# Four-direction selective-scan image block followed by eight-head attention

A Trainium2 kernel in raw Bass, and a series of changes to it. Each change is traced through the code, then its result is given.

Each engine runs its own loop over the images and is ordered against the others by counted semaphores. For each of four directions, 6 groups of 12 scan steps run. In each step TensorE broadcasts rows into PSUM banks 0 to 3, ScalarE forms the decay, VectorE multiplies and scans, and GpSimd multiplies by `c_rep`; once per three steps TensorE sums the states into banks 4 and 5. VectorE evacuates those sums into `y_acc`, which the sync queue stores to DRAM. After a layer norm and projections, attention computes scores from bf16 split parts, exponentials on ScalarE, and value sums with a ones column for the denominators, and adds the projected result to `xres`.

## The inputs

The reference program's inputs, by name, type and shape:

~~~text
x: float32 [8, 96, 48, 48]
L0_conv_in_proj_w: float32 [384, 96]
L0_conv_conv_w: float32 [192, 1, 3, 3]
L0_conv_conv_b: float32 [192]
L0_conv_x_proj_w: float32 [4, 44, 192]
L0_conv_dt_w: float32 [4, 192, 12]
L0_conv_dt_b: float32 [4, 192]
L0_conv_A_logs: float32 [768, 16]
L0_conv_Ds: float32 [768]
L0_conv_ln_w: float32 [192]
L0_conv_ln_b: float32 [192]
L0_conv_out_proj_w: float32 [96, 192]
L1_conv_w_qkv: float32 [288, 96]
L1_conv_w_dw: float32 [288, 1, 3, 3]
L1_conv_w_proj: float32 [96, 96]
~~~

## The kernel

This version passes the check below. Parts that the changes do not touch are left out, as marked.

~~~python
from contextlib import ExitStack
import concourse.bass as bass
from concourse import mybir
F32 = mybir.dt.float32
BF16 = mybir.dt.bfloat16
ALU = mybir.AluOpType
ACT = mybir.ActivationFunctionType
C, H, W = 96, 48, 48
L = H * W
DI, DA, DB = 192, 128, 64
K, N, R = 4, 16, 12
PC = 384
NPC = L // PC
SC = 2 * PC
NG = DI // 32
TG = 4
SPT = L // SC
SPG = TG * SPT
QL = L // 4
HQ = QL // 2
HEADS, HD = 8, 12
HG = 4
MB = L // 128
TERMS = 9
KS_ORDER = (0, 2, 1, 3)
SCALE = float(HD) ** -0.5
GN_EPS, LN_EPS, NORM_EPS = 1e-5, 1e-5, 1e-12
PADW = W + 2
PADL = (H + 2) * PADW
LN_EXP_TABLES = "natural_log_exp_and_others"
DVE_CHAIN, ACT_CHAIN = 95, 2
class Chain:
    def __init__(self, engine, sem, b, count):
        self.engine, self.sem, self.base, self.count, self.n = engine, sem, b * count, count, 0
    def mark(self, ins):
        ins.then_inc(self.sem, 1)
        self.n += 1
        return self.n
    def wait(self, n=None):
        self.engine.wait_ge(self.sem, self.base + (self.n if n is None else n))
    def link(self, ins):
        self.mark(ins)
        self.wait()
    def end(self):
        assert self.n == self.count, (self.n, self.count)
def build(nc, NB, a, out):
    ctx = ExitStack()
    with ctx:
        def sb(name, shape, dt=F32):
            return ctx.enter_context(nc.sbuf_tensor(name, shape, dt))
        def sem(name):
            return ctx.enter_context(nc.semaphore(name))
# ... lines 53 to 94 left out
        P_OF = (DA, DB)
# ... lines 96 to 114 left out
        nrt = [work[0:C, 3 * L + (2 + i) * PC:3 * L + (3 + i) * PC] for i in range(2)]
        k_parts = em[:, :].bitcast(BF16)[0:TERMS * HD, :].rearrange("p (h l) -> p h l", h=HG)
        q_parts = [slots[0:TERMS * HD, s * HG * PC:(s + 1) * HG * PC].rearrange("p (h l) -> p h l", h=HG)
                   for s in range(2)]
        probs = [parts_in[:, (4 + i) * PC:(5 + i) * PC] for i in range(8)]
        v_cols = y_acc[:, 0:MB * HEADS * 13].rearrange("p (m d) -> p m d", d=13)
        ATT = MB * HEADS * 13
        att_o, att_r, att_n = (y_acc[:, ATT + i * PC:ATT + (i + 1) * PC] for i in range(3))
        ps = ctx.enter_context(nc.psum_tensor("ps", [128, 8, 512], F32))
        bc_dram = nc.dram_tensor("bc_scratch", [128, L], F32).ap()
        part_dram = [nc.dram_tensor(f"part_scratch{q}", [NG, 3, 32, L], BF16).ap() for q in range(2)]
        y_dram = nc.dram_tensor("y_scratch", [2, DI, L], F32).ap()
        qk_dram = nc.dram_tensor("qk_scratch", [2, 3, C, L], BF16).ap()
        names = """w_loaded const_set eps_set skip_summed x_loaded gn_stat gn_mean gn_dev gn_var gn_std xn_ready
            inp_mm inp_ev pads_zero conv_done u_ready xd_mm xd_ev bc_stored rep_loaded
            dt_mm dt_ev dt_max sp_ln delta_ready s1_ready r1_ready s2_ready s3_ready
            dbc ubc da_ready b_ready h_ready hc_ready hc_used y_ev y_stored y_loaded y_summed
            ln_mean ln_cent ln_sq ln_var ln_std z_mm z_act g_ready o_mm o_ev
            qkv_mm qkv_ev qkv_zero qkv_conv n_sq n_ss n_rt n_mul a_s1 a_r1 a_s2 a_s3 a_stored
            v_tr v_ev v_ones pv_zero ks_loaded s_done exp_done pv_done o_copied den_done on_ready pj_done
            xo_done out_stored dve_chain act_chain""".split()
        s = {n: sem(n) for n in names}
        passed = {e.engine: sem(f"passed_{n}") for n, e in (("act", nc.scalar), ("dve", nc.vector),
                                                            ("pool", nc.gpsimd), ("sp", nc.sync))}
        part_stored = [sem(f"part_stored{q}") for q in range(2)]
        st_loaded = [sem(f"st_loaded{i}") for i in range(2)]
        qs_loaded = [sem(f"qs_loaded{i}") for i in range(2)]
        def piece(c):
            return slice(c * PC, (c + 1) * PC)
        def bank(i, p=128, n=PC):
            return ps[0:p, i, 0:n]
        def square(ap):
            return ap.rearrange("p (h w) -> p h w", w=W)
        def swapped(ap):
            return ap.rearrange("p (h w) -> p w h", w=W)
        def window(pad, tap):
            dy, dx = divmod(tap, 3)
            return pad.rearrange("p (h w) -> p h w", w=PADW)[:, dy:dy + H, dx:dx + W]
        def pad_rows(pad, c):
            rows = PC // W
            return pad.rearrange("p (h w) -> p h w", w=PADW)[:, 1 + c * rows:1 + (c + 1) * rows, 1:1 + W]
        loads = [(in_proj, "in_projT"), (taps[0], "taps_a"), (taps[1], "taps_b"),
                 (conv_bias[0], "conv_b_a"), (conv_bias[1], "conv_b_b"), (xdt[0], "xdt_a"), (xdt[1], "xdt_b"),
                 (xbc[0], "xbc_a"), (xbc[1], "xbc_b"), (dt_proj, "dt_projT"), (dt_bias[0], "dt_b_a"),
                 (dt_bias[1], "dt_b_b"), (a_cols, "a_logs"), (skip[0], "ds_a"), (skip[1], "ds_b"),
                 (ln_w[0], "ln_w_a"), (ln_w[1], "ln_w_b"), (ln_b[0], "ln_b_a"), (ln_b[1], "ln_b_b"),
                 (out_proj[0], "out_proj_a"), (out_proj[1], "out_proj_b"), (qkv_w, "qkv_wT"),
                 (qkv_taps, "qkv_taps"), (proj_w, "proj_wT"), (pick_channel, "pick_channel"),
                 (sum_states, "sum_states"), (group_mean, "group_mean"), (mean192, "mean192"),
                 (head_ones, "head_ones"), (ident, "ident"), (pick_den, "pick_den")]
        W_LOADED = 16 * len(loads)
        def apart(engine):
            engine.sem_inc(passed[engine.engine], 1)
        block = ctx.enter_context(nc.Block())
        @block.sync
        def _(sp):
            for dst, name in loads:
                sp.dma_start(dst[:, :], a[name]).then_inc(s["w_loaded"], 16)
            def load_parts(kidx, g, slot):
                for q in range(2):
                    src = part_dram[q].rearrange("g s d l -> g (s d) l")
                    sp.dma_start(st[slot][q], src[bass.ds(g, 1), :, :].rearrange("g p l -> (g p) l"))\
                      .then_inc(st_loaded[slot], 16)
            def scan_prep(b, kk):
                kidx, k = b * K + kk, KS_ORDER[kk]
                sp.wait_ge(s["bc_stored"], 16 * (b + 1))
                apart(sp)
                sp.wait_ge(s["hc_ready"], kidx * NG * SPG)
                for j, dst in enumerate((b_rep, c_rep)):
                    row = bc_dram[32 * k + N * j:32 * k + N * (j + 1), :]
                    sp.dma_start(dst, bass.AP(row.tensor, row.offset, [[0, 8], [L, N], [1, L]]))\
                      .then_inc(s["rep_loaded"], 16)
                for t in range(2):
                    for q in range(2):
                        sp.wait_ge(s["s3_ready"], kidx * 4 + 2 * t + q + 1)
                        for r in range(3):
                            dst = part_dram[q][4 * t:4 * t + P_OF[t] // 32, r, :, :]
                            sp.dma_start(dst, parts[q][r][0:P_OF[t], :]).then_inc(part_stored[q], 16)
            def scan(b, kk):
                kidx = b * K + kk
                for q in range(2):
                    sp.wait_ge(part_stored[q], 96 * (kidx + 1))
                for g in range(2):
                    load_parts(kidx, g, g)
                with sp.Fori(1, NG // 2) as pair:
                    g = pair * 2
                    for j in range(2):
                        sp.wait_ge(s["ubc"], kidx * (NG * SPG) + g * SPG + (j - 1) * SPG)
                        apart(sp)
                        load_parts(kidx, g + j, j)
                if kk % 2:
                    sp.wait_ge(s["y_ev"], (kidx + 1) * NG)
                    for j in range(4):
                        dst = y_dram[kk // 2, :, j * QL:(j + 1) * QL].rearrange("(g d) r -> d g r", d=32)
                        src = y_acc[32 * j:32 * j + 32, :].rearrange("p (g r) -> p g r", r=QL)
                        sp.dma_start(dst, src).then_inc(s["y_stored"], 16)
            with sp.Fori(0, NB) as b:
                sp.wait_ge(s["out_stored"], b * 16)
                apart(sp)
                sp.dma_start(xres[:, :], a["x"][bass.ds(b, 1), :, :].rearrange("b c l -> (b c) l"))\
                  .then_inc(s["x_loaded"], 16)
                sp.wait_ge(s["xd_ev"], (b + 1) * NPC)
                sp.dma_start(bc_dram, bc_stage).then_inc(s["bc_stored"], 16)
                for kk in range(K):
                    scan_prep(b, kk)
                    scan(b, kk)
                sp.wait_ge(s["y_stored"], (b + 1) * 128)
                sp.dma_start(y[0], y_dram[0, 0:DA, :]).then_inc(s["y_loaded"], 16)
                sp.dma_start(y[1], y_dram[0, DA:DI, :]).then_inc(s["y_loaded"], 16)
                sp.dma_start(yt[0], y_dram[1, 0:DA, :]).then_inc(s["y_loaded"], 16)
                sp.dma_start(yt[1], y_dram[1, DA:DI, :]).then_inc(s["y_loaded"], 16)
                for t in range(2):
                    sp.wait_ge(s["a_s3"], b * 2 + t + 1)
                    for r in range(3):
                        sp.dma_start(qk_dram[t, r], parts[t][r][0:C, :]).then_inc(s["a_stored"], 16)
                sp.wait_ge(s["a_stored"], (b + 1) * 96)
                def load_q(hg, n, slot):
                    for t in range(TERMS):
                        src = qk_dram[0, t // 3, hg * HG * HD:(hg + 1) * HG * HD, :]\
                            .rearrange("(h d) l -> d h l", d=HD)[:, :, bass.ds(n * PC, PC)]
                        sp.dma_start(q_parts[slot][t * HD:(t + 1) * HD], src).then_inc(qs_loaded[slot], 16)
                for hg in range(2):
                    if hg:
                        sp.wait_ge(s["s_done"], (b * 2 + hg) * NPC * MB * HG)
                    for t in range(TERMS):
                        src = qk_dram[1, t % 3, hg * HG * HD:(hg + 1) * HG * HD, :]\
                            .rearrange("(h d) l -> d h l", d=HD)
                        sp.dma_start(k_parts[t * HD:(t + 1) * HD], src).then_inc(s["ks_loaded"], 16)
                    for n in range(2):
                        load_q(hg, n, n)
                    with sp.Fori(1, NPC // 2) as pair:
                        n = pair * 2
                        for j in range(2):
                            sp.wait_ge(s["s_done"], ((b * 2 + hg) * NPC + n + (j - 1)) * (MB * HG))
                            apart(sp)
                            load_q(hg, n + j, j)
                sp.wait_ge(s["xo_done"], (b + 1) * 2 * NPC)
                apart(sp)
                sp.dma_start(out[bass.ds(b, 1), :, :].rearrange("b c l -> (b c) l"), xres[:, :])\
                  .then_inc(s["out_stored"], 16)
            sp.wait_ge(s["out_stored"], NB * 16)
        @block.gpsimd
        def _(pool):
            def scan_step(kidx, g, i, c, cc, first):
                n = kidx * (NG * SPG) + g * SPG + (i * SPT + c)
                pool.wait_ge(s["h_ready"], n + 1)
                if c == 0 and not (first and i < 2):
                    pool.wait_ge(s["hc_used"], kidx * (NG * TG) + g * TG + (i - 1))
                cols = slice(cc * SC, (cc + 1) * SC)
                pool.tensor_tensor(hc[i % 2][:, cols], h_ring[(i * SPT + c) % 2], c_rep[:, cols], ALU.mult)\
                    .then_inc(s["hc_ready"], 1)
            with pool.Fori(0, NB) as b:
                pool.wait_ge(s["out_stored"], b * 16)
                apart(pool)
                pool.memset(pads[0], 0.0)
                pool.memset(pads[1], 0.0).then_inc(s["pads_zero"], 1)
                for kk in range(K):
                    kidx = b * K + kk
                    def chunk(c):
                        return SPT - 1 - c if KS_ORDER[kk] >= 2 else c
                    pool.wait_ge(s["rep_loaded"], 32 * (kidx + 1))
                    for i in range(TG):
                        for c in range(SPT):
                            scan_step(kidx, 0, i, c, chunk(c), True)
                    with pool.Fori(1, NG) as g:
                        for i in range(TG):
                            for c in range(SPT):
                                scan_step(kidx, g, i, c, chunk(c), False)
                pool.wait_ge(s["y_summed"], b + 1)
                apart(pool)
                for t in range(3):
                    ins = pool.memset(qkv_pads[t], 0.0)
                ins.then_inc(s["qkv_zero"], 1)
        @block.scalar
        def _(act):
            act.wait_ge(s["w_loaded"], W_LOADED)
            act.activation(a_cols[:, :], a_cols[:, :], ACT.Exp).then_inc(s["const_set"], 1)
            act.wait_ge(s["const_set"], 1)
            act.mul(a_cols[:, :], a_cols[:, :], -1.0).then_inc(s["const_set"], 1)
            act.wait_ge(s["const_set"], 2)
            act.wait_ge(s["eps_set"], 1)
            def group_std(b, t):
                act.wait_ge(s["gn_var"], b * 2 + t + 1)
                act.activation(gn[:, 2:3], ps[0:C, 6, 0:1], ACT.Sqrt, bias=gn_eps[0:C, :]).then_inc(s["gn_std"], 1)
            def scan_step(kidx, k, g, i, c, first):
                n = kidx * (NG * SPG) + g * SPG + (i * SPT + c)
                act.wait_ge(s["dbc"], n + 1)
                if not (first and i * SPT + c < 2):
                    act.wait_ge(s["h_ready"], n - 1)
                apart(act)
                act.activation(da_ring[(i * SPT + c) % 2].rearrange("p (a r) -> p a r", a=2), ps[:, 0:2, 0:PC],
                               ACT.Exp, scale=a_cols[:, bass.ds(g * TG + (k * NG * TG + i), 1)])\
                    .then_inc(s["da_ready"], 1)
            with act.Fori(0, NB) as b:
                chain = Chain(act, s["act_chain"], b, ACT_CHAIN)
                group_std(b, 0)
# ... lines 311 to 327 left out
                for kk in range(K):
                    kidx, k = b * K + kk, KS_ORDER[kk]
                    act.wait_ge(s["hc_used"], kidx * (NG * TG))
                    act.wait_ge(s["bc_stored"], 16 * (b + 1))
                    for t in range(2):
# ... lines 333 to 404 left out
                for t in range(2):
                    act.wait_ge(s["a_r1"], b * 2 + t + 1)
                    act.copy(parts[t][1][0:C, :], qkv[t]).then_inc(s["a_s2"], 1)
                def exps(hg, n, slot, first):
                    col = (b * 2 + hg) * NPC + n
                    for m in range(MB):
                        if not (first and m < 2):
                            act.wait_ge(s["pv_done"], col * MB + (m - 1))
                        for h in range(HG):
                            act.wait_ge(s["s_done"], col * (MB * HG) + (m * HG + h + 1))
                            act.activation(probs[(m % 2) * HG + h], bank(h), ACT.Exp, scale=SCALE)\
                                .then_inc(s["exp_done"], 1)
                for hg in range(2):
                    exps(hg, 0, 0, True)
                    with act.Fori(1, NPC) as n:
                        exps(hg, n, 0, False)
                chain.end()
        @block.vector
        def _(dve):
            dve.memset(gn_eps[:, :], GN_EPS).then_inc(s["eps_set"], 1)
# ... lines 425 to 427 left out
                   .then_inc(s["skip_summed"], 1)
            dve.wait_ge(s["skip_summed"], 2)
            def group_norm(b, t, chain):
                for c in range(NPC):
                    ins = dve.bn_stats(stats[:, 6 * c:6 * c + 6], xres[:, piece(c)])
                chain.link(ins)
                apart(dve)
                dve.bn_aggr(mv[:, :], stats[:, :]).then_inc(s["gn_stat"], 1)
                dve.wait_ge(s["gn_mean"], b * 2 + t + 1)
                chain.link(dve.tensor_copy(gn[:, 0:1], ps[0:C, 7, 0:1]))
                chain.link(dve.tensor_tensor(gn[:, 1:2], mv[:, 0:1], gn[:, 0:1], ALU.subtract))
                dve.scalar_tensor_tensor(out=gn[:, 3:4], in0=gn[:, 1:2], scalar=gn[:, 1:2], in1=mv[:, 1:2],
                                         op0=ALU.mult, op1=ALU.add).then_inc(s["gn_dev"], 1)
# ... lines 441 to 444 left out
            def conv(chain, jobs, done):
                marks = {}
                for tap in range(9):
                    for j, (dst, pad, w) in enumerate(jobs):
                        if tap == 0:
                            ins = dve.tensor_scalar(square(dst), window(pad, 0), w[:, 0:1], None, ALU.mult)
                        else:
                            chain.wait(marks[j])
                            ins = dve.scalar_tensor_tensor(out=square(dst), in0=window(pad, tap),
                                                           scalar=w[:, tap:tap + 1], in1=square(dst),
                                                           op0=ALU.mult, op1=ALU.add)
                        if tap == 8 and j == len(jobs) - 1:
                            ins.then_inc(s[done], 1)
                        else:
                            marks[j] = chain.mark(ins)
            def mult_b(kidx, g, n_in, cc, first):
                n = kidx * (NG * SPG) + g * SPG + n_in
                dve.wait_ge(s["ubc"], n + 1)
                if not (first and n_in < 3):
                    dve.wait_ge(s["h_ready"], n - 2)
                cols = slice(cc * SC, (cc + 1) * SC)
                dve.tensor_tensor(b_ring[n_in % 3].rearrange("p (a r) -> p a r", a=2), ps[:, 2:4, 0:PC],
                                  b_rep[:, cols].rearrange("p (a r) -> p a r", a=2), ALU.mult)\
                   .then_inc(s["b_ready"], 1)
            def scan_step(kidx, g, n_in, back, first):
                n = kidx * (NG * SPG) + g * SPG + n_in
                dve.wait_ge(s["da_ready"], n + 1)
                dve.wait_ge(s["b_ready"], n + 1)
                dve.wait_ge(s["h_ready"], n)
                if n_in % SPT:
                    prev = h_ring[(n_in + 1) % 2]
                    init = prev[:, 0:1] if back else prev[:, SC - 1:SC]
                else:
                    init = 0.0
                if not (first and n_in < 2):
                    dve.wait_ge(s["hc_ready"], n - 1)
                o, d0, d1 = h_ring[n_in % 2], da_ring[n_in % 2], b_ring[n_in % 3]
                if back:
                    o, d0, d1 = o[:, ::-1], d0[:, ::-1], d1[:, ::-1]
                dve.tensor_tensor_scan(o, d0, d1, init, ALU.mult, ALU.add).then_inc(s["h_ready"], 1)
            def y_evacuate(kidx, g, add):
                dve.wait_ge(s["hc_used"], (kidx * NG + g + 1) * TG)
                dst = y_acc[:, bass.ds(g * QL, QL)].rearrange("p (a r) -> p a r", a=2)
                src = ps[:, 4:6, 0:HQ]
                if add:
                    dve.tensor_tensor(dst, src, dst, ALU.add).then_inc(s["y_ev"], 1)
                else:
                    dve.tensor_copy(dst, src).then_inc(s["y_ev"], 1)
            with dve.Fori(0, NB) as b:
                chain = Chain(dve, s["dve_chain"], b, DVE_CHAIN)
# ... lines 495 to 498 left out
                for kk in range(K):
                    kidx, k = b * K + kk, KS_ORDER[kk]
                    back = k >= 2
                    for t in range(2):
# ... lines 503 to 520 left out
                            dve.wait_ge(s["s2_ready"], kidx * 4 + 2 * t + q + 1)
                            dve.tensor_tensor(parts[q][2][0:p, :], x, parts[q][1][0:p, :], ALU.subtract)\
                               .then_inc(s["s3_ready"], 1)
                    dve.wait_ge(s["rep_loaded"], 32 * (kidx + 1))
                    for q in range(2):
                        dve.wait_ge(part_stored[q], 96 * (kidx + 1))
                    if kk % 2 == 0:
                        dve.wait_ge(s["y_stored"], b * 128 + kk * 32)
                    def chunk(n_in):
                        return SPT - 1 - n_in % SPT if back else n_in % SPT
                    def group(g, first):
                        mult_b(kidx, g, 0, chunk(0), first)
                        for n_in in range(SPG):
                            if n_in + 1 < SPG:
                                mult_b(kidx, g, n_in + 1, chunk(n_in + 1), first)
                            scan_step(kidx, g, n_in, back, first)
                            if n_in == SPT + 1 and not first:
                                y_evacuate(kidx, g - 1, kk % 2)
                    group(0, True)
                    with dve.Fori(1, NG) as g:
                        group(g, False)
                    y_evacuate(kidx, NG - 1, kk % 2)
                dve.wait_ge(s["y_loaded"], 64 * (b + 1))
                marks = [chain.mark(dve.tensor_tensor(square(y[t]), square(y[t]), swapped(yt[t]), ALU.add))
                         for t in range(2)]
                for t in range(2):
                    chain.wait(marks[t])
                    ins = dve.scalar_tensor_tensor(out=y[t], in0=u[t], scalar=skip_sum[t][:, :], in1=y[t],
                                                   op0=ALU.mult, op1=ALU.add)
                ins.then_inc(s["y_summed"], 1)
                dve.wait_ge(s["y_summed"], b + 1)
                for c in range(NPC):
                    dve.wait_ge(s["ln_mean"], b * NPC + c + 1)
# ... lines 554 to 587 left out
                ins.then_inc(s["pv_zero"], 1)
                dve.memset(v_cols[:, :, HD:HD + 1], 1.0).then_inc(s["v_ones"], 1)
                n_all = 2 * NPC
                for n in range(n_all):
# ... lines 592 to 606 left out
                for j in range(5):
                    m0, m1 = 4 * j, min(4 * j + 4, MB)
                    dve.wait_ge(s["v_tr"], b * 5 + j + 1)
                    src = ps[:, 2 + j % 2, 0:(m1 - m0) * C].rearrange("p (m d) -> p m d", d=HD)
                    dve.tensor_copy(v_cols[:, m0 * HEADS:m1 * HEADS, 0:HD], src).then_inc(s["v_ev"], 1)
                def finish(hg, n, slot):
                    col = (b * 2 + hg) * NPC + n
                    dve.wait_ge(s["pv_done"], (col + 1) * MB)
                    dve.tensor_copy(att_o, bank(4)).then_inc(s["o_copied"], 1)
                    dve.wait_ge(s["den_done"], col + 1)
                    chain_r = dve.reciprocal(att_r, bank(6))
                    chain_r.then_inc(s["on_ready"], 1)
                    dve.wait_ge(s["on_ready"], col * 2 + 1)
                    dve.tensor_tensor(att_n, att_o, att_r, ALU.mult).then_inc(s["on_ready"], 1)
                    dve.wait_ge(s["pj_done"], col + 1)
                    x = xres[:, bass.ds(n * PC, PC)]
                    dve.tensor_tensor(x, x, bank(7, C), ALU.add).then_inc(s["xo_done"], 1)
# ... lines 624 to 628 left out
        def _(pe):
            pe.wait_ge(s["w_loaded"], W_LOADED)
            def group_stats(b, t):
                pe.wait_ge(s["gn_stat"], b * 2 + t + 1)
                pe.matmul(ps[0:C, 7, 0:1], group_mean[:, :], mv[:, 0:1], start=True, stop=True)\
                  .then_inc(s["gn_mean"], 1)
                pe.wait_ge(s["gn_dev"], b * 2 + t + 1)
                pe.matmul(ps[0:C, 6, 0:1], group_mean[:, :], gn[:, 3:4], start=True, stop=True)\
                  .then_inc(s["gn_var"], 1)
                pe.wait_ge(s["xn_ready"], b * 2 + t + 1)
            def broadcast(kidx, g, i, c, cc, slot):
                n = kidx * (NG * SPG) + g * SPG + (i * SPT + c)
                pick = pick_channel[:, i * 128:(i + 1) * 128]
                for q, (free, full) in enumerate((("da_ready", "dbc"), ("b_ready", "ubc"))):
                    pe.wait_ge(s[free], n)
                    for j in range(2):
                        col = cc * SC + j * PC
                        ins = pe.matmul(ps[:, 2 * q + j, 0:PC], pick, st[slot][q][:, col:col + PC],
                                        start=True, stop=True)
                    ins.then_inc(s[full], 1)
            def sum_tile(kidx, g, i):
                pe.wait_ge(s["hc_ready"], (kidx * (NG * TG) + g * TG + (i + 1)) * SPT)
                if i == 0:
                    pe.wait_ge(s["y_ev"], kidx * NG + g)
                for hh in range(2):
                    for j in range(4):
                        col = j * QL + hh * HQ
                        ins = pe.matmul(ps[32 * j:32 * j + 32, 4 + hh, 0:HQ], sum_states[:, 32 * i:32 * i + 32],
                                        hc[i % 2][:, col:col + HQ], start=(i == 0), stop=(i == TG - 1))
                ins.then_inc(s["hc_used"], 1)
            with pe.Fori(0, NB) as b:
                group_stats(b, 0)
# ... lines 661 to 677 left out
                for kk in range(K):
                    kidx, k = b * K + kk, KS_ORDER[kk]
                    for t in range(2):
                        for c in range(NPC):
# ... lines 682 to 687 left out
                    pe.wait_ge(s["dt_ev"], (kidx + 1) * 2 * NPC)
                    def chunk(c):
                        return SPT - 1 - c if k >= 2 else c
                    def group(g, first, slot):
                        pe.wait_ge(st_loaded[slot], kidx * (32 * NG // 2) + (g - slot) * 16 + 32)
                        for i in range(TG):
                            for c in range(SPT):
                                broadcast(kidx, g, i, c, chunk(c), slot)
                            if i:
                                sum_tile(kidx, g, i - 1)
                            elif not first:
                                sum_tile(kidx, g - 1, TG - 1)
                    group(0, True, 0)
                    group(1, False, 1)
                    with pe.Fori(1, NG // 2) as pair:
                        g = pair * 2
                        group(g, False, 0)
                        group(g + 1, False, 1)
                    sum_tile(kidx, NG - 1, TG - 1)
                pe.wait_ge(s["y_summed"], b + 1)
                for c in range(NPC + 1):
                    if c < NPC:
                        if c >= 2:
                            pe.wait_ge(s["ln_cent"], b * NPC + c - 1)
                        pe.matmul(bank(c % 2), mean192[:, :], y[0][:, piece(c)], start=True, stop=False)
                        pe.matmul(bank(c % 2), mean192[0:DB, :], y[1][:, piece(c)], start=False, stop=True)\
                          .then_inc(s["ln_mean"], 1)
                    if c:
# ... lines 716 to 756 left out
                for j in range(5):
                    if j >= 2:
                        pe.wait_ge(s["v_ev"], b * 5 + j - 1)
                    for m in range(4 * j, min(4 * j + 4, MB)):
                        col = (m % 4) * C
                        ins = pe.transpose(ps[:, 2 + j % 2, col:col + C], qkv[2][:, m * 128:(m + 1) * 128],
# ... lines 763 to 767 left out
                pe.wait_ge(s["n_rt"], (b + 1) * n_all)
                def scores(hg, n, slot, m, first):
                    col = ((b * 2 + hg) * NPC + n) * (MB * HG) + m * HG
                    for h in range(HG):
                        if not (first and m == 0):
                            pe.wait_ge(s["exp_done"], col + (h - HG + 1))
                        pe.matmul(bank(h), k_parts[:, h, m * 128:(m + 1) * 128], q_parts[slot][:, h, :],
                                  start=True, stop=True).then_inc(s["s_done"], 1)
                def values(hg, n, m):
                    col = (b * 2 + hg) * NPC + n
                    pe.wait_ge(s["exp_done"], col * (MB * HG) + (m + 1) * HG)
                    if m == 0:
                        pe.wait_ge(s["o_copied"], col)
                    for h in range(HG):
                        ins = pe.matmul(ps[32 * h:32 * h + 13, 4, 0:PC], v_cols[:, m * HEADS + hg * HG + h, :],
                                        probs[(m % 2) * HG + h], start=(m == 0), stop=(m == MB - 1))
                    ins.then_inc(s["pv_done"], 1)
                def denominators(hg, n):
                    col = (b * 2 + hg) * NPC + n
                    pe.wait_ge(s["o_copied"], col + 1)
                    pe.matmul(bank(6), pick_den[:, :], att_o, start=True, stop=True).then_inc(s["den_done"], 1)
                def project(hg, n):
                    col = (b * 2 + hg) * NPC + n
                    pe.wait_ge(s["on_ready"], col * 2 + 2)
                    pe.matmul(bank(7, C), proj_w[:, hg * C:(hg + 1) * C], att_n, start=True, stop=True)\
                      .then_inc(s["pj_done"], 1)
                def columns(hg, n, slot, first):
                    pe.wait_ge(qs_loaded[slot], (b * 2 + hg) * (3 * 16 * TERMS) + (n - slot) * (8 * TERMS)
                               + 16 * TERMS)
                    for m in range(MB):
                        scores(hg, n, slot, m, first)
                        if m:
                            values(hg, n, m - 1)
                        if m == 3 and not first:
                            denominators(hg, n - 1)
                        if m == 9 and not first:
                            project(hg, n - 1)
                    values(hg, n, MB - 1)
                for hg in range(2):
                    pe.wait_ge(s["ks_loaded"], (b * 2 + hg + 1) * 16 * TERMS)
                    columns(hg, 0, 0, True)
                    columns(hg, 1, 1, False)
                    with pe.Fori(1, NPC // 2) as pair:
                        n = pair * 2
                        columns(hg, n, 0, False)
                        columns(hg, n + 1, 1, False)
                    denominators(hg, NPC - 1)
                    project(hg, NPC - 1)
                pe.wait_ge(s["xo_done"], (b + 1) * 2 * NPC)
def kernel(**inputs):
# ... lines 818 to 822 left out
    NB = x.shape[0]
    w = {n.replace("L0_conv_", "").replace("L1_conv_", "l1_"): np.asarray(v) for n, v in inputs.items()}
    def cols(m):
        m = np.ascontiguousarray(m)
        return m[0:DA], m[DA:DI]
# ... lines 828 to 849 left out
    for h in range(HEADS):
        r = 32 * (h % HG)
        proj[r:r + HD, h // HG, :] = w["l1_w_proj"][:, h * HD:(h + 1) * HD].T
    arrays["proj_wT"] = proj.reshape(128, 2 * C)
    pick = np.zeros((3, 32, TG, 8, N), f32)
# ... lines 855 to 862 left out
    arrays["group_mean"] = np.kron(np.eye(32), np.full((per, per), 1.0 / per)).astype(f32)
    arrays["mean192"] = np.full((128, 128), 1.0 / DI, f32)
    arrays["head_ones"] = np.kron(np.eye(HEADS), np.ones((HD, HD))).astype(f32)
    arrays["ident"] = np.eye(C, dtype=f32)
    den = np.zeros((128, 128), f32)
    for h in range(HG):
        den[32 * h + HD, 32 * h:32 * h + 32] = 1
    arrays["pick_den"] = den
    arrays = {f"in_{n}": np.ascontiguousarray(v) for n, v in arrays.items()}
    nc = bacc.Bacc("TRN2", target_bir_lowering=False, num_devices=1)
    aps = {n[3:]: nc.dram_tensor(n, v.shape, mybir.dt.from_np(v.dtype), kind="ExternalInput").ap()
           for n, v in arrays.items()}
    out = nc.dram_tensor("out", (NB, C, L), F32, kind="ExternalOutput").ap()
    build(nc, NB, aps, out)
    got = run_bass_kernel_spmd(nc, [arrays], core_ids=[0]).results[0]["out"]
    return got.reshape(NB, C, H, W)
~~~

## The check

Each version is built for the chip and then run in the instruction-level simulator with its race detector on. The run must end, and the outputs must be finite and agree with the reference within bounds. A version can fail by a data race (a PSUM bank conflict among them), a semaphore race, a deadlock, NaN or inf, wrong values, a read of memory that it has not written, or a refusal by the build. The simulator fills memory that was never written with NaN and refuses most reads of bytes that still belong to an earlier tile.

## Change 1, to the kernel above

This one passes the check and is taken as given; some later changes start from it.

~~~diff
--- before.py
+++ after.py
@@ -128,14 +128,12 @@
         names = """w_loaded const_set eps_set skip_summed x_loaded gn_stat gn_mean gn_dev gn_var gn_std xn_ready
             inp_mm inp_ev pads_zero conv_done u_ready xd_mm xd_ev bc_stored rep_loaded
             dt_mm dt_ev dt_max sp_ln delta_ready s1_ready r1_ready s2_ready s3_ready
-            dbc ubc da_ready b_ready h_ready hc_ready hc_used y_ev y_stored y_loaded y_summed
+            st_used dbc ubc da_ready b_ready h_ready hc_ready hc_used y_ev y_stored y_loaded y_summed
             ln_mean ln_cent ln_sq ln_var ln_std z_mm z_act g_ready o_mm o_ev
             qkv_mm qkv_ev qkv_zero qkv_conv n_sq n_ss n_rt n_mul a_s1 a_r1 a_s2 a_s3 a_stored
             v_tr v_ev v_ones pv_zero ks_loaded s_done exp_done pv_done o_copied den_done on_ready pj_done
             xo_done out_stored dve_chain act_chain""".split()
         s = {n: sem(n) for n in names}
-        passed = {e.engine: sem(f"passed_{n}") for n, e in (("act", nc.scalar), ("dve", nc.vector),
-                                                            ("pool", nc.gpsimd), ("sp", nc.sync))}
         part_stored = [sem(f"part_stored{q}") for q in range(2)]
         st_loaded = [sem(f"st_loaded{i}") for i in range(2)]
         qs_loaded = [sem(f"qs_loaded{i}") for i in range(2)]
@@ -163,8 +161,6 @@
                  (sum_states, "sum_states"), (group_mean, "group_mean"), (mean192, "mean192"),
                  (head_ones, "head_ones"), (ident, "ident"), (pick_den, "pick_den")]
         W_LOADED = 16 * len(loads)
-        def apart(engine):
-            engine.sem_inc(passed[engine.engine], 1)
         block = ctx.enter_context(nc.Block())
         @block.sync
         def _(sp):
@@ -178,7 +174,6 @@
             def scan_prep(b, kk):
                 kidx, k = b * K + kk, KS_ORDER[kk]
                 sp.wait_ge(s["bc_stored"], 16 * (b + 1))
-                apart(sp)
                 sp.wait_ge(s["hc_ready"], kidx * NG * SPG)
                 for j, dst in enumerate((b_rep, c_rep)):
                     row = bc_dram[32 * k + N * j:32 * k + N * (j + 1), :]
@@ -200,7 +195,6 @@
                     g = pair * 2
                     for j in range(2):
                         sp.wait_ge(s["ubc"], kidx * (NG * SPG) + g * SPG + (j - 1) * SPG)
-                        apart(sp)
                         load_parts(kidx, g + j, j)
                 if kk % 2:
                     sp.wait_ge(s["y_ev"], (kidx + 1) * NG)
@@ -210,7 +204,6 @@
                         sp.dma_start(dst, src).then_inc(s["y_stored"], 16)
             with sp.Fori(0, NB) as b:
                 sp.wait_ge(s["out_stored"], b * 16)
-                apart(sp)
                 sp.dma_start(xres[:, :], a["x"][bass.ds(b, 1), :, :].rearrange("b c l -> (b c) l"))\
                   .then_inc(s["x_loaded"], 16)
                 sp.wait_ge(s["xd_ev"], (b + 1) * NPC)
@@ -246,10 +239,8 @@
                         n = pair * 2
                         for j in range(2):
                             sp.wait_ge(s["s_done"], ((b * 2 + hg) * NPC + n + (j - 1)) * (MB * HG))
-                            apart(sp)
                             load_q(hg, n + j, j)
                 sp.wait_ge(s["xo_done"], (b + 1) * 2 * NPC)
-                apart(sp)
                 sp.dma_start(out[bass.ds(b, 1), :, :].rearrange("b c l -> (b c) l"), xres[:, :])\
                   .then_inc(s["out_stored"], 16)
             sp.wait_ge(s["out_stored"], NB * 16)
@@ -265,7 +256,6 @@
                     .then_inc(s["hc_ready"], 1)
             with pool.Fori(0, NB) as b:
                 pool.wait_ge(s["out_stored"], b * 16)
-                apart(pool)
                 pool.memset(pads[0], 0.0)
                 pool.memset(pads[1], 0.0).then_inc(s["pads_zero"], 1)
                 for kk in range(K):
@@ -281,7 +271,6 @@
                             for c in range(SPT):
                                 scan_step(kidx, g, i, c, chunk(c), False)
                 pool.wait_ge(s["y_summed"], b + 1)
-                apart(pool)
                 for t in range(3):
                     ins = pool.memset(qkv_pads[t], 0.0)
                 ins.then_inc(s["qkv_zero"], 1)
@@ -301,7 +290,6 @@
                 act.wait_ge(s["dbc"], n + 1)
                 if not (first and i * SPT + c < 2):
                     act.wait_ge(s["h_ready"], n - 1)
-                apart(act)
                 act.activation(da_ring[(i * SPT + c) % 2].rearrange("p (a r) -> p a r", a=2), ps[:, 0:2, 0:PC],
                                ACT.Exp, scale=a_cols[:, bass.ds(g * TG + (k * NG * TG + i), 1)])\
                     .then_inc(s["da_ready"], 1)
@@ -431,7 +419,6 @@
                 for c in range(NPC):
                     ins = dve.bn_stats(stats[:, 6 * c:6 * c + 6], xres[:, piece(c)])
                 chain.link(ins)
-                apart(dve)
                 dve.bn_aggr(mv[:, :], stats[:, :]).then_inc(s["gn_stat"], 1)
                 dve.wait_ge(s["gn_mean"], b * 2 + t + 1)
                 chain.link(dve.tensor_copy(gn[:, 0:1], ps[0:C, 7, 0:1]))
~~~

## Change 2, on top of change 1

~~~diff
--- before.py
+++ after.py
@@ -128,7 +128,7 @@
         names = """w_loaded const_set eps_set skip_summed x_loaded gn_stat gn_mean gn_dev gn_var gn_std xn_ready
             inp_mm inp_ev pads_zero conv_done u_ready xd_mm xd_ev bc_stored rep_loaded
             dt_mm dt_ev dt_max sp_ln delta_ready s1_ready r1_ready s2_ready s3_ready
-            st_used dbc ubc da_ready b_ready h_ready hc_ready hc_used y_ev y_stored y_loaded y_summed
+            dbc ubc da_ready b_ready h_ready hc_ready hc_used y_ev y_stored y_loaded y_summed
             ln_mean ln_cent ln_sq ln_var ln_std z_mm z_act g_ready o_mm o_ev
             qkv_mm qkv_ev qkv_zero qkv_conv n_sq n_ss n_rt n_mul a_s1 a_r1 a_s2 a_s3 a_stored
             v_tr v_ev v_ones pv_zero ks_loaded s_done exp_done pv_done o_copied den_done on_ready pj_done
@@ -853,7 +853,7 @@
     arrays["ident"] = np.eye(C, dtype=f32)
     den = np.zeros((128, 128), f32)
     for h in range(HG):
-        den[32 * h + HD, 32 * h:32 * h + 32] = 1
+        den[32 * h + HD, 32 * h:32 * h + HD] = 1
     arrays["pick_den"] = den
     arrays = {f"in_{n}": np.ascontiguousarray(v) for n, v in arrays.items()}
     nc = bacc.Bacc("TRN2", target_bir_lowering=False, num_devices=1)
~~~

This change narrows the ones in `pick_den` from 32 to `HD` columns per head, and drops the name `st_used`. Two things are to be checked: whether the `HD` output rows of each head still receive that head's denominator, and whether `att_r` and `att_n` are finite on every partition that the `project` matmul reads.

`values` writes thirteen rows per head, `ps[32 * h:32 * h + 13, 4, 0:PC]`. Row `32 * h + HD` is the product with the 1.0 from `dve.memset(v_cols[:, :, HD:HD + 1], 1.0)`, so it holds the denominator, and `finish` copies the bank to `att_o`. In `denominators`, output row m is the sum over k of `pick_den[k, m]` times `att_o[k]`. Columns `32 * h` to `32 * h + 11` still hold a 1 in row `32 * h + 12`. The twelve value rows of each head therefore receive that head's denominator.

Columns `32 * h + 12` to `32 * h + 31` now hold zeros only: 20 per head, 80 of 128 over four heads. Their rows of `bank(6)` are 0 for finite `att_o`. `dve.reciprocal(att_r, bank(6))` covers all 128 partitions, so 80 of them become infinite in `att_r`, which is a slice of `y_acc`.

`att_n` then multiplies `att_o` by these infinities, and `project` contracts over all 128 partitions. Infinity times any weight, zero included, is not finite, so every column sum of `bank(7, C)` is spoiled and added to `xres`.

Verdict: it produces NaN or inf.

Result: the version produced NaN or inf.

~~~text
NonfiniteError: y_acc has 30720 nonfinite elements, 62.5%
~~~

## Change 3, on top of change 1

~~~diff
--- before.py
+++ after.py
@@ -128,7 +128,7 @@
         names = """w_loaded const_set eps_set skip_summed x_loaded gn_stat gn_mean gn_dev gn_var gn_std xn_ready
             inp_mm inp_ev pads_zero conv_done u_ready xd_mm xd_ev bc_stored rep_loaded
             dt_mm dt_ev dt_max sp_ln delta_ready s1_ready r1_ready s2_ready s3_ready
-            st_used dbc ubc da_ready b_ready h_ready hc_ready hc_used y_ev y_stored y_loaded y_summed
+            dbc ubc da_ready b_ready h_ready hc_ready hc_used y_ev y_stored y_loaded y_summed
             ln_mean ln_cent ln_sq ln_var ln_std z_mm z_act g_ready o_mm o_ev
             qkv_mm qkv_ev qkv_zero qkv_conv n_sq n_ss n_rt n_mul a_s1 a_r1 a_s2 a_s3 a_stored
             v_tr v_ev v_ones pv_zero ks_loaded s_done exp_done pv_done o_copied den_done on_ready pj_done
@@ -521,7 +521,7 @@
                             if n_in + 1 < SPG:
                                 mult_b(kidx, g, n_in + 1, chunk(n_in + 1), first)
                             scan_step(kidx, g, n_in, back, first)
-                            if n_in == SPT + 1 and not first:
+                            if n_in == 2 * SPT - 1 and not first:
                                 y_evacuate(kidx, g - 1, kk % 2)
                     group(0, True)
                     with dve.Fori(1, NG) as g:
~~~

This change moves the call of `y_evacuate` inside a group from step `SPT + 1` to step `2 * SPT - 1`, and drops the name `st_used`. Two things are to be checked: whether every broadcast that `mult_b` and `scan_step` await before that call is issued ahead of `sum_tile`'s wait on `y_ev`, and whether PSUM banks 4 and 5 keep the previous group's sums until then.

In group 1 of the first direction PE issues the broadcasts of steps 0 to 2, then `sum_tile(kidx, g - 1, TG - 1)`, then the broadcasts of steps 3 to 5, then `sum_tile(kidx, g, 0)`. That call needs `hc_ready` ≥ 15, which step 2 supplies, and then `y_ev` ≥ 1. With 12 broadcasts from group 0, `ubc` stands at 18 there. The broadcast of step 6 comes behind this wait.

On DVE each pass of `group` calls `mult_b` for step `n_in + 1` before `scan_step`. `2 * SPT - 1` is 5, so `y_evacuate` stands behind the `mult_b` of step 6, which awaits `ubc` ≥ 12 + 6 + 1 = 19. Not every awaited broadcast is issued ahead of the `y_ev` wait.

Banks 4 and 5 are safe: their next writer is `sum_tile(kidx, 1, 0)`, and it is the one held at `y_ev`. The circle is closed: PE holds the nineteenth broadcast until `y_ev` is 1, and DVE raises `y_ev` only after the nineteenth broadcast. The kernel deadlocks.

Verdict: it deadlocks.

Result: the version deadlocked.

~~~text
DeadlockException: Deadlock detected!
simulate(): machine quiescent with 38 timeline(s) still parked — deadlock:
  Core 0: PE waits for DVE, DVE waits for PE.
  The program has branches, so an instruction said to be still to come may never run.
  Core 0: PE is stuck at I-6461 (Matmult, kernel.py:643): y_ev (Sem136) is 0 and must be >= 1. DVE I-4391 (TensorCopy, kernel.py:479) would ad
~~~

## Change 4, to the kernel above

~~~diff
--- before.py
+++ after.py
@@ -179,7 +179,8 @@
                 kidx, k = b * K + kk, KS_ORDER[kk]
                 sp.wait_ge(s["bc_stored"], 16 * (b + 1))
                 apart(sp)
-                sp.wait_ge(s["hc_ready"], kidx * NG * SPG)
+                if kk:
+                    sp.wait_ge(s["hc_ready"], kidx * (NG * SPG))
                 for j, dst in enumerate((b_rep, c_rep)):
                     row = bc_dram[32 * k + N * j:32 * k + N * (j + 1), :]
                     sp.dma_start(dst, bass.AP(row.tensor, row.offset, [[0, 8], [L, N], [1, L]]))\
@@ -209,8 +210,6 @@
                         src = y_acc[32 * j:32 * j + 32, :].rearrange("p (g r) -> p g r", r=QL)
                         sp.dma_start(dst, src).then_inc(s["y_stored"], 16)
             with sp.Fori(0, NB) as b:
-                sp.wait_ge(s["out_stored"], b * 16)
-                apart(sp)
                 sp.dma_start(xres[:, :], a["x"][bass.ds(b, 1), :, :].rearrange("b c l -> (b c) l"))\
                   .then_inc(s["x_loaded"], 16)
                 sp.wait_ge(s["xd_ev"], (b + 1) * NPC)
@@ -252,7 +251,8 @@
                 apart(sp)
                 sp.dma_start(out[bass.ds(b, 1), :, :].rearrange("b c l -> (b c) l"), xres[:, :])\
                   .then_inc(s["out_stored"], 16)
-            sp.wait_ge(s["out_stored"], NB * 16)
+                sp.wait_ge(s["out_stored"], (b + 1) * 16)
+                apart(sp)
         @block.gpsimd
         def _(pool):
             def scan_step(kidx, g, i, c, cc, first):
@@ -264,8 +264,6 @@
                 pool.tensor_tensor(hc[i % 2][:, cols], h_ring[(i * SPT + c) % 2], c_rep[:, cols], ALU.mult)\
                     .then_inc(s["hc_ready"], 1)
             with pool.Fori(0, NB) as b:
-                pool.wait_ge(s["out_stored"], b * 16)
-                apart(pool)
                 pool.memset(pads[0], 0.0)
                 pool.memset(pads[1], 0.0).then_inc(s["pads_zero"], 1)
                 for kk in range(K):
@@ -285,6 +283,8 @@
                 for t in range(3):
                     ins = pool.memset(qkv_pads[t], 0.0)
                 ins.then_inc(s["qkv_zero"], 1)
+                pool.wait_ge(s["out_stored"], (b + 1) * 16)
+                apart(pool)
         @block.scalar
         def _(act):
             act.wait_ge(s["w_loaded"], W_LOADED)
@@ -470,7 +470,8 @@
                 n = kidx * (NG * SPG) + g * SPG + n_in
                 dve.wait_ge(s["da_ready"], n + 1)
                 dve.wait_ge(s["b_ready"], n + 1)
-                dve.wait_ge(s["h_ready"], n)
+                if not (first and n_in == 0):
+                    dve.wait_ge(s["h_ready"], n)
                 if n_in % SPT:
                     prev = h_ring[(n_in + 1) % 2]
                     init = prev[:, 0:1] if back else prev[:, SC - 1:SC]
@@ -524,8 +525,8 @@
                     dve.wait_ge(s["rep_loaded"], 32 * (kidx + 1))
                     for q in range(2):
                         dve.wait_ge(part_stored[q], 96 * (kidx + 1))
-                    if kk % 2 == 0:
-                        dve.wait_ge(s["y_stored"], b * 128 + kk * 32)
+                    if kk == 2:
+                        dve.wait_ge(s["y_stored"], b * 128 + 64)
                     def chunk(n_in):
                         return SPT - 1 - n_in % SPT if back else n_in % SPT
                     def group(g, first):
@@ -636,19 +637,20 @@
                 pe.matmul(ps[0:C, 6, 0:1], group_mean[:, :], gn[:, 3:4], start=True, stop=True)\
                   .then_inc(s["gn_var"], 1)
                 pe.wait_ge(s["xn_ready"], b * 2 + t + 1)
-            def broadcast(kidx, g, i, c, cc, slot):
+            def broadcast(kidx, g, i, c, cc, slot, first):
                 n = kidx * (NG * SPG) + g * SPG + (i * SPT + c)
                 pick = pick_channel[:, i * 128:(i + 1) * 128]
                 for q, (free, full) in enumerate((("da_ready", "dbc"), ("b_ready", "ubc"))):
-                    pe.wait_ge(s[free], n)
+                    if not (first and i + c == 0):
+                        pe.wait_ge(s[free], n)
                     for j in range(2):
                         col = cc * SC + j * PC
                         ins = pe.matmul(ps[:, 2 * q + j, 0:PC], pick, st[slot][q][:, col:col + PC],
                                         start=True, stop=True)
                     ins.then_inc(s[full], 1)
-            def sum_tile(kidx, g, i):
+            def sum_tile(kidx, g, i, first=False):
                 pe.wait_ge(s["hc_ready"], (kidx * (NG * TG) + g * TG + (i + 1)) * SPT)
-                if i == 0:
+                if i == 0 and not first:
                     pe.wait_ge(s["y_ev"], kidx * NG + g)
                 for hh in range(2):
                     for j in range(4):
@@ -692,9 +694,9 @@
                         pe.wait_ge(st_loaded[slot], kidx * (32 * NG // 2) + (g - slot) * 16 + 32)
                         for i in range(TG):
                             for c in range(SPT):
-                                broadcast(kidx, g, i, c, chunk(c), slot)
+                                broadcast(kidx, g, i, c, chunk(c), slot, first)
                             if i:
-                                sum_tile(kidx, g, i - 1)
+                                sum_tile(kidx, g, i - 1, first)
                             elif not first:
                                 sum_tile(kidx, g - 1, TG - 1)
                     group(0, True, 0)
@@ -773,10 +775,10 @@
                             pe.wait_ge(s["exp_done"], col + (h - HG + 1))
                         pe.matmul(bank(h), k_parts[:, h, m * 128:(m + 1) * 128], q_parts[slot][:, h, :],
                                   start=True, stop=True).then_inc(s["s_done"], 1)
-                def values(hg, n, m):
+                def values(hg, n, m, first):
                     col = (b * 2 + hg) * NPC + n
                     pe.wait_ge(s["exp_done"], col * (MB * HG) + (m + 1) * HG)
-                    if m == 0:
+                    if m == 0 and not (hg == 0 and first):
                         pe.wait_ge(s["o_copied"], col)
                     for h in range(HG):
                         ins = pe.matmul(ps[32 * h:32 * h + 13, 4, 0:PC], v_cols[:, m * HEADS + hg * HG + h, :],
@@ -797,12 +799,12 @@
                     for m in range(MB):
                         scores(hg, n, slot, m, first)
                         if m:
-                            values(hg, n, m - 1)
+                            values(hg, n, m - 1, first)
                         if m == 3 and not first:
                             denominators(hg, n - 1)
                         if m == 9 and not first:
                             project(hg, n - 1)
-                    values(hg, n, MB - 1)
+                    values(hg, n, MB - 1, first)
                 for hg in range(2):
                     pe.wait_ge(s["ks_loaded"], (b * 2 + hg + 1) * 16 * TERMS)
                     columns(hg, 0, 0, True)
~~~

This change moves the `out_stored` waits to the end of the image loops and skips several waits at the first step of an image or direction. Two things are to be checked: whether the waits skipped in `broadcast`, `sum_tile`, `scan_step` and `values` are implied by waits already passed, and whether the moved waits keep the next image's writes of `xres` and `pads` behind their last readers.

PE's `sum_tile(kidx - 1, 5, 3)` awaited `hc_ready` ≥ 72 * kidx. Each Pool product awaits its `h_ready`, and each scan its `da_ready` and `b_ready`, so all three counts cover the waits that `broadcast` skips. DVE's last `y_evacuate` awaited `hc_used` ≥ 24 * kidx, which rests on those counts and covers `scan_step`. `sum_tile(kidx, 0, 0)` still awaits `hc_ready` ≥ 72 * kidx + 3, fed by scans queued behind that evacuation; the page "PSUM — Partial Sum Buffer" of the Trainium skill calls VectorE's queue strict FIFO. `values` skips `o_copied` ≥ 12 * b, which `denominators(1, 5)` awaited. `scan_prep` skips a count that `sp`'s own `y_ev` wait implies, and `y_stored` ≥ 128 * b lies behind `y_loaded` ≥ 64 * b.

`sp` and `pool` end image b at `out_stored` ≥ 16 * (b + 1), so the next `xres` load and `pads` memset are issued after the store has landed. That store follows `xo_done` ≥ 12 * (b + 1) from `finish`, the image's last vector work. Pool owes image b nothing after `qkv_zero`, so its wait blocks no engine.

Verdict: it passes the check.

Result: the version passed the check.

## Change 5, on top of change 1

~~~diff
--- before.py
+++ after.py
@@ -128,7 +128,7 @@
         names = """w_loaded const_set eps_set skip_summed x_loaded gn_stat gn_mean gn_dev gn_var gn_std xn_ready
             inp_mm inp_ev pads_zero conv_done u_ready xd_mm xd_ev bc_stored rep_loaded
             dt_mm dt_ev dt_max sp_ln delta_ready s1_ready r1_ready s2_ready s3_ready
-            st_used dbc ubc da_ready b_ready h_ready hc_ready hc_used y_ev y_stored y_loaded y_summed
+            dbc ubc da_ready b_ready h_ready hc_ready hc_used y_ev y_stored y_loaded y_summed
             ln_mean ln_cent ln_sq ln_var ln_std z_mm z_act g_ready o_mm o_ev
             qkv_mm qkv_ev qkv_zero qkv_conv n_sq n_ss n_rt n_mul a_s1 a_r1 a_s2 a_s3 a_stored
             v_tr v_ev v_ones pv_zero ks_loaded s_done exp_done pv_done o_copied den_done on_ready pj_done
@@ -457,8 +457,8 @@
                 n = kidx * (NG * SPG) + g * SPG + n_in
                 dve.wait_ge(s["da_ready"], n + 1)
                 dve.wait_ge(s["b_ready"], n + 1)
-                dve.wait_ge(s["h_ready"], n)
                 if n_in % SPT:
+                    dve.wait_ge(s["h_ready"], n)
                     prev = h_ring[(n_in + 1) % 2]
                     init = prev[:, 0:1] if back else prev[:, SC - 1:SC]
                 else:
~~~

This change makes `scan_step` on the vector engine wait on `h_ready` only when it reads a previous state from `h_ring`, and drops the name `st_used`. Two things are to be checked: whether the `hc_ready` wait alone frees the `h_ring` slot when `n_in % SPT` is zero, and whether the first step of a direction is ordered after the last users of its slot.

In the first group of the first direction step 2 reads `prev[:, SC - 1:SC]` of `h_ring[1]` as its `init`. Step 3 has `n_in % SPT` equal to 0, starts from 0.0 and writes the whole of `h_ring[1]`. It awaits `da_ready` ≥ 4, `b_ready` ≥ 4 and `hc_ready` ≥ 2. The activation behind the first awaited `h_ready` ≥ 2. The `mult_b` behind the second is issued ahead of step 2 and awaited `h_ready` ≥ 1. The third shows that Pool has read step 1's state. None of them needs `h_ready` 3, which step 2 raises. The `hc_ready` wait frees the slot from Pool, but not from step 2's read.

The first step of a later direction follows the previous `y_evacuate(kidx, NG - 1, kk % 2)`. Its `hc_used` wait implies all 72 products of that direction, hence all its scans, so that place holds.

The page "PSUM — Partial Sum Buffer" of the Trainium skill calls VectorE's queue strict FIFO, so on the chip step 3 starts after step 2. The race detector requires a wait or an explicit drain between these two vector instructions, and by its rule the write is a data race.

Verdict: it fails with a data race.

Result: the version failed with a data race.

~~~text
RaceCondition: Single-core race (core 0)
WRITE(work) without proper synchronization with prior op READ(work) which is DVE instruction #54, but this WRITE is only synchronized with DVE instructions through #53.
Prior Instruction I-4217 : DVE TensorScalarPtr wait:S[hc_ready]>=R[DVE_tmp_4189] out=[dt.float32@work_set+3072:[[9216, 128], [1, 768]]] in=[dt.float32@work_set:[[9216, 128], [1, 768]], dt.float32@work_set+4607:[[9216, 128], [1, 1]], dt.float32@b_third_set:[[768, 128], [1, 768]]] op0=AluOpType.mult reverse0=False op1=AluOpType.add reverse1=False apply_transpose=False is_tensor_scalar_addr=False is_scalar_tensor_tensor=True is_tensor_tensor_scan=True negate_second_output=False  update:S[h_ready]++1
[cut]
~~~

## Change 6, on top of change 1

~~~diff
--- before.py
+++ after.py
@@ -128,7 +128,7 @@
         names = """w_loaded const_set eps_set skip_summed x_loaded gn_stat gn_mean gn_dev gn_var gn_std xn_ready
             inp_mm inp_ev pads_zero conv_done u_ready xd_mm xd_ev bc_stored rep_loaded
             dt_mm dt_ev dt_max sp_ln delta_ready s1_ready r1_ready s2_ready s3_ready
-            st_used dbc ubc da_ready b_ready h_ready hc_ready hc_used y_ev y_stored y_loaded y_summed
+            dbc ubc da_ready b_ready h_ready hc_ready hc_used y_ev y_stored y_loaded y_summed
             ln_mean ln_cent ln_sq ln_var ln_std z_mm z_act g_ready o_mm o_ev
             qkv_mm qkv_ev qkv_zero qkv_conv n_sq n_ss n_rt n_mul a_s1 a_r1 a_s2 a_s3 a_stored
             v_tr v_ev v_ones pv_zero ks_loaded s_done exp_done pv_done o_copied den_done on_ready pj_done
@@ -457,15 +457,15 @@
                 n = kidx * (NG * SPG) + g * SPG + n_in
                 dve.wait_ge(s["da_ready"], n + 1)
                 dve.wait_ge(s["b_ready"], n + 1)
-                dve.wait_ge(s["h_ready"], n)
                 if n_in % SPT:
+                    dve.wait_ge(s["h_ready"], n)
                     prev = h_ring[(n_in + 1) % 2]
                     init = prev[:, 0:1] if back else prev[:, SC - 1:SC]
                 else:
                     init = 0.0
                 if not (first and n_in < 2):
                     dve.wait_ge(s["hc_ready"], n - 1)
-                o, d0, d1 = h_ring[n_in % 2], da_ring[n_in % 2], b_ring[n_in % 3]
+                o, d0, d1 = h_ring[n_in % 2], da_ring[n_in % 2], b_ring[n_in % 2]
                 if back:
                     o, d0, d1 = o[:, ::-1], d0[:, ::-1], d1[:, ::-1]
                 dve.tensor_tensor_scan(o, d0, d1, init, ALU.mult, ALU.add).then_inc(s["h_ready"], 1)
~~~

This change moves `scan_step`'s `h_ready` wait into the branch that reads a previous state, indexes its `b_ring` operand modulo 2, and drops the name `st_used`. Two things are to be checked: whether a step that starts from 0.0 finds its `h_ring` slot free without that wait, and whether each step reads the `b_ring` slot that `mult_b` filled for it.

Step 3 of the first group starts from 0.0 and writes `h_ring[1]`, whose last column step 2 reads as `init`. It awaits `da_ready` ≥ 4, `b_ready` ≥ 4 and `hc_ready` ≥ 2. These reach back to `h_ready` 2 and to the `mult_b` of step 3, which is issued ahead of step 2. `h_ready` 3, raised by step 2, is not among them, so the slot is not shown free.

`mult_b` fills `b_ring[n_in % 3]`: steps 0, 1, 2 and 3 fill slots 0, 1, 2 and 0. `scan_step` now reads `b_ring[n_in % 2]`, which agrees for steps 0 and 1. Step 2 reads slot 0, while its product lies in slot 2. In `group` the `mult_b` of step 3, the writer of slot 0, is issued just before that scan. Step 2 awaits `b_ready` ≥ 3, `da_ready` ≥ 3, `h_ready` ≥ 2 and `hc_ready` ≥ 1, and none of these covers the fourth `mult_b`.

The read of `b_ring[0]` thus races with that write. It is met before the other fault, because step 2 precedes step 3 on the vector queue. A chip would also scan with a product of the wrong step.

Verdict: it fails with a data race.

Result: the version failed with a data race.

~~~text
RaceCondition: Single-core race (core 0)
READ(work) without proper synchronization with prior op WRITE(work) which is DVE instruction #53, but this READ is only synchronized with DVE instructions through #52.
Prior Instruction I-4212 : DVE TensorTensor wait:S[h_ready]>=R[DVE_tmp_4189] out=[dt.float32@work_set+1536:[[9216, 128], [1, 768]]] in=[dt.float32@ps_set+1024:[[4096, 128], [512, 2], [1, 384]], dt.float32@rep_set:[[4608, 128], [1, 768]]] op=AluOpType.mult  update:S[b_ready]++1
[cut]
~~~

## Change 7, on top of change 1

~~~diff
--- before.py
+++ after.py
@@ -194,7 +194,7 @@
                 with sp.Fori(1, NG // 2) as pair:
                     g = pair * 2
                     for j in range(2):
-                        sp.wait_ge(s["ubc"], kidx * (NG * SPG) + g * SPG + (j - 1) * SPG)
+                        sp.wait_ge(s["st_used"], kidx * NG + g + (j - 1))
                         load_parts(kidx, g + j, j)
                 if kk % 2:
                     sp.wait_ge(s["y_ev"], (kidx + 1) * NG)
@@ -457,8 +457,8 @@
                 n = kidx * (NG * SPG) + g * SPG + n_in
                 dve.wait_ge(s["da_ready"], n + 1)
                 dve.wait_ge(s["b_ready"], n + 1)
-                dve.wait_ge(s["h_ready"], n)
                 if n_in % SPT:
+                    dve.wait_ge(s["h_ready"], n)
                     prev = h_ring[(n_in + 1) % 2]
                     init = prev[:, 0:1] if back else prev[:, SC - 1:SC]
                 else:
@@ -521,7 +521,7 @@
                             if n_in + 1 < SPG:
                                 mult_b(kidx, g, n_in + 1, chunk(n_in + 1), first)
                             scan_step(kidx, g, n_in, back, first)
-                            if n_in == SPT + 1 and not first:
+                            if n_in == 2 * SPT - 1 and not first:
                                 y_evacuate(kidx, g - 1, kk % 2)
                     group(0, True)
                     with dve.Fori(1, NG) as g:
@@ -633,6 +633,7 @@
                         ins = pe.matmul(ps[:, 2 * q + j, 0:PC], pick, st[slot][q][:, col:col + PC],
                                         start=True, stop=True)
                     ins.then_inc(s[full], 1)
+                return ins
             def sum_tile(kidx, g, i):
                 pe.wait_ge(s["hc_ready"], (kidx * (NG * TG) + g * TG + (i + 1)) * SPT)
                 if i == 0:
~~~

This change gates the reloads of `st` on `st_used`, returns the last matmul from `broadcast`, makes `scan_step`'s `h_ready` wait conditional, and calls `y_evacuate` at step `2 * SPT - 1`. Two things are to be checked: whether `st_used` reaches each count that `scan` awaits, and whether all that the vector engine awaits before `y_evacuate` is issued ahead of `sum_tile`'s `y_ev` wait.

The kernel's list of names has no `st_used`; the version this one starts from adds the name, and this diff adds only a wait on it. `broadcast` returns `ins`, but `group` calls it as a bare statement and drops the value. The count stays 0, while the reload for group 2 awaits 0 * 6 + 2 - 1 = 1.

In group 1 `y_evacuate` now stands behind the `mult_b` of step 6, which awaits `ubc` ≥ 19. PE has issued 18 broadcasts when `sum_tile(0, 1, 0)` awaits `y_ev` ≥ 1. That circle also cannot open.

Group 0 runs whether or not these two waits open. Step 2 there reads `prev[:, SC - 1:SC]` of `h_ring[1]`, and step 3, with `n_in % SPT` equal to 0, overwrites `h_ring[1]` without an `h_ready` wait. Its remaining waits are `da_ready` ≥ 4, resting on `h_ready` 2, `b_ready` ≥ 4, raised by a `mult_b` issued ahead of step 2, and `hc_ready` ≥ 2, for step 1. No semaphore orders the write after step 2's read, so the detector meets this data race first.

Verdict: it fails with a data race.

Result: the version failed with a data race.

~~~text
RaceCondition: Single-core race (core 0)
WRITE(work) without proper synchronization with prior op READ(work) which is DVE instruction #54, but this WRITE is only synchronized with DVE instructions through #53.
Prior Instruction I-4201 : DVE TensorScalarPtr wait:S[hc_ready]>=R[DVE_tmp_4173] out=[dt.float32@work_set+3072:[[9216, 128], [1, 768]]] in=[dt.float32@work_set:[[9216, 128], [1, 768]], dt.float32@work_set+4607:[[9216, 128], [1, 1]], dt.float32@b_third_set:[[768, 128], [1, 768]]] op0=AluOpType.mult reverse0=False op1=AluOpType.add reverse1=False apply_transpose=False is_tensor_scalar_addr=False is_scalar_tensor_tensor=True is_tensor_tensor_scan=True negate_second_output=False  update:S[h_ready]++1
[cut]
~~~
